# Cross-attention with column-normalised softmax, output projection, ReLU and residual

A Trainium2 kernel in Tile, and a series of changes to it. Each change is traced through the code, then its result is given.

The kernel loops over 32 batches, and within each batch over four query tiles per half, forming every large product from seven block products (`Seven`) that accumulate in PSUM banks of the pool `ps_m`. TensorE multiplies, VectorE combines blocks and reduces, ScalarE applies the exponential and bias copies, and GpSimd forms block sums and issues accumulating DMAs, while `nc.sync` loads and stores. The `InOrder` wrappers use `tc.issue_after` to keep the instructions that each of these four engines receives through them in code order, and Tile adds the semaphores and slot waits. The energies `e` and the block sums `et` have one slot each in pool `ep`, and `scratch` is the first tile of tag `et`. The tail of one batch's `Attention` is issued during the next batch, so the previous batch's `et` is still read there before the new one is written.

## The reference

~~~python
import numpy as np
import jax
import jax.numpy as jnp
def _softmax(x, axis=-1):
    return jax.nn.softmax(x, axis=axis)
def _gelu(x):
    return jax.nn.gelu(x, approximate=True)
def _silu(x):
    return jax.nn.silu(x)
def _sigmoid(x):
    return jax.nn.sigmoid(x)
def _layernorm(x, axis=-1, eps=1e-05):
    m = jnp.mean(x, axis=axis, keepdims=True)
    v = jnp.var(x, axis=axis, keepdims=True)
    return (x - m) / jnp.sqrt(v + eps)
def _scatter_add(tgt, idx, src, axis=0):
    return tgt.at[idx].add(src)
def _segment_sum(src, seg, n):
    return jax.ops.segment_sum(src, seg, n)
kernel_name = 'mk_xattn_seq_d1_seqx_r2_879c67'
def setup_inputs(seed: int=0):
    np.random.seed(seed)
    _w = jnp.asarray
    def _rec_inputs():
        import jax
        import jax.numpy as jnp
        _rk = jax.random.key(seed)
        x = 7.22e-05 + 1 * jax.random.normal(jax.random.fold_in(_rk, 1), (32, 256, 1024), jnp.float32)
        _lenS = 256 - jax.random.randint(jax.random.fold_in(_rk, 7), (32,), 0, max(1, 256 // 4) + 1, jnp.int32)
        _lenS2 = 256 - jax.random.randint(jax.random.fold_in(_rk, 8), (32,), 0, max(1, 256 // 4) + 1, jnp.int32)
        _ctx_2048P = jax.random.normal(jax.random.fold_in(_rk, 11), (32, 16, 1024), jnp.float32)
        _ctx_2048c = jax.random.dirichlet(jax.random.fold_in(_rk, 511), 0.3 * jnp.ones((16,), jnp.float32), (32, 256))
        _ctx_2048t = jnp.einsum('bsk,bkd->bsd', _ctx_2048c, _ctx_2048P)
        _ctx_2048t = _ctx_2048t * jax.lax.rsqrt(jnp.mean(jnp.square(_ctx_2048t)) + 1e-12) * 0.953939
        ctx_2048 = 4.13588e-05 + 0.999923 * (_ctx_2048t + 0.3 * jax.random.normal(jax.random.fold_in(_rk, 611), (32, 256, 1024), jnp.float32))
        return (x, ctx_2048)
    x, ctx_2048 = _rec_inputs()
    def _L0_xattn_setup():
        import jax, jax.numpy as jnp
        import numpy as np
        B, C, N = (8, 256, 1024)
        key = jax.random.key(seed)
        ks = jax.random.split(key, 7)
        s = 1.0 / np.sqrt(C)
        return {'x': jax.random.normal(ks[0], (B, C, N), dtype=jnp.float32), 'y': jax.random.normal(ks[1], (B, C, N), dtype=jnp.float32), 'w_qk': jax.random.normal(ks[2], (C, C), dtype=jnp.float32) * s, 'w_v': jax.random.normal(ks[3], (C, C), dtype=jnp.float32) * s, 'b_v': jax.random.normal(ks[4], (C,), dtype=jnp.float32) * s, 'w_t': jax.random.normal(ks[5], (C, C), dtype=jnp.float32) * s, 'b_t': jax.random.normal(ks[6], (C,), dtype=jnp.float32) * s}
    _L0_xattn_all = _L0_xattn_setup()
    _L0_xattn_in = {k: v for k, v in _L0_xattn_all.items() if k in ('w_qk', 'w_v', 'b_v', 'w_t', 'b_t')}
    del _L0_xattn_all
    return {'x': x, 'ctx_2048': ctx_2048, 'L0_xattn_w_qk': _L0_xattn_in['w_qk'], 'L0_xattn_w_v': _L0_xattn_in['w_v'], 'L0_xattn_b_v': _L0_xattn_in['b_v'], 'L0_xattn_w_t': _L0_xattn_in['w_t'], 'L0_xattn_b_t': _L0_xattn_in['b_t']}
def reference(x, ctx_2048, L0_xattn_w_qk, L0_xattn_w_v, L0_xattn_b_v, L0_xattn_w_t, L0_xattn_b_t):
    import jax
    import jax.numpy as jnp
    def _L0_xattn_ref(x, y, w_qk, w_v, b_v, w_t, b_t):
        import jax, jax.numpy as jnp
        import numpy as np
        B, C, N = (8, 256, 1024)
        x_q = jnp.einsum('oc,bcn->bno', w_qk, y)
        x_k = jnp.einsum('oc,bcn->bon', w_qk, x)
        x_v = jnp.einsum('oc,bcn->bon', w_v, x) + b_v[None, :, None]
        energy = jnp.einsum('bnc,bcm->bnm', x_q, x_k)
        attention = jax.nn.softmax(energy, axis=-1)
        attention = attention / (1e-07 + attention.sum(axis=1, keepdims=True))
        x_r = jnp.einsum('bcn,bnm->bcm', x_v, attention)
        x_r = jax.nn.relu(jnp.einsum('oc,bcn->bon', w_t, x - x_r) + b_t[None, :, None])
        return x + x_r
    x = _L0_xattn_ref(x, ctx_2048, L0_xattn_w_qk, L0_xattn_w_v, L0_xattn_b_v, L0_xattn_w_t, L0_xattn_b_t)
    return x
_drawn_inputs = setup_inputs
def setup_inputs(seed=0):
    import zlib
    import numpy as np
    out = dict(_drawn_inputs(seed))
    spreads = {}
    factors = {}
    for name, (base, spread) in spreads.items():
        noise = np.random.default_rng([zlib.crc32(name.encode()), seed]).standard_normal(out[name].shape)
        drawn = base * np.exp(spread * noise) if base else spread * noise
        out[name] = jnp.asarray(drawn.astype(out[name].dtype))
    for name, factor in factors.items():
        out[name] = (out[name] * factor).astype(out[name].dtype)
    return out
~~~

## The kernel

This version passes the check below.

~~~python
from contextlib import ExitStack, nullcontext
import concourse.bass as bass
import concourse.tile as tile
from concourse import mybir
from concourse.bass import ts
from concourse.masks import make_identity
from concourse._compat import with_exitstack
F32 = mybir.dt.float32
AF = mybir.ActivationFunctionType
ALU = mybir.AluOpType
AX = mybir.AxisListType
@with_exitstack
def kernel_body(
    ctx: ExitStack,
    tc: tile.TileContext,
    x: bass.AP,
    y: bass.AP,
    w_qk: bass.AP,
    w_v: bass.AP,
    b_v: bass.AP,
    w_t: bass.AP,
    b_t: bass.AP,
    out: bass.AP,
):
    nc = tc.nc
    B, C, N = x.shape
    P = 128
    KC = C // P
    NT = N // P
    MB = 512
    MH = N // MB
    HT = NT // 2
    EPS = 1e-7
    G32 = 32
    NG = P // G32
    NB = N // G32
    BIG = 3.0e38
    const = ctx.enter_context(tc.tile_pool(name="const", bufs=1))
    xp = ctx.enter_context(tc.tile_pool(name="xp", bufs=2))
    yp = ctx.enter_context(tc.tile_pool(name="yp", bufs=1))
    ps_m = ctx.enter_context(tc.tile_pool(name="ps_m", bufs=8, space=bass.MemoryType.PSUM))
    class InOrder:
        def __init__(self, engine):
            self.engine = engine
            self.last = None
        def __getattr__(self, name):
            def call(*args, **kwargs):
                behind = nullcontext() if self.last is None else tc.issue_after(self.last.ins)
                with behind:
                    self.last = getattr(self.engine, name)(*args, **kwargs)
                return self.last
            return call
    pe, dve, act, pool = (InOrder(g) for g in (nc.tensor, nc.vector, nc.scalar, nc.gpsimd))
    def bank(name):
        return ps_m.tile([P, MB], F32, tag="m", name=name)
    loaded = {}
    def load(tag, b, pieces=1):
        from_, p = (x, xp) if tag == "x" else (y, yp)
        to = p.tile([P, KC, N], F32, tag=tag, name=f"{tag}_{b}")
        from_ = from_[b].rearrange("(k p) n -> p k n", p=P)
        W = KC // pieces
        for j in range(pieces):
            nc.sync.dma_start(to[:, ts(j, W)], from_[:, ts(j, W)])
        loaded[tag, b] = to
    def quarters(from_):
        return from_.rearrange("(k p) (h n) -> p k h n", p=P, h=MH)
    def corners(from_):
        q = quarters(from_)[:, 0, 0, :]
        return bass.AP(
            tensor=q.tensor, offset=q.offset, ap=[q.ap[0], [P * N + MB, 2], q.ap[-1]]
        )
    def accumulate(into, from_):
        return pool.dma_start(into, from_, accum_op=ALU.add)
    ep = ctx.enter_context(tc.tile_pool(name="ep", bufs=1))
    scratch = ep.tile([P, 3, HT, MB], F32, tag="et", name="scratch").rearrange(
        "p j t m -> p (j t) m"
    )
    def room(j):
        return scratch[:, j, : KC * C].rearrange("p (k c) -> p k c", k=KC)
    wqk, wv, wt = room(0), room(1), room(2)
    ident = scratch[:, 3, :P]
    bv = scratch[:, 4, :KC].rearrange("p (k o) -> p k o", o=1)
    bt = const.tile([P, KC, 1], F32, name="bt")
    nbt = const.tile([P, KC, 1], F32, name="nbt")
    uc = const.tile([P, 1, C], F32, name="uc")
    nc.sync.dma_start(wqk, w_qk.rearrange("(k p) c -> p k c", p=P))
    load("x", 0, KC)
    nc.sync.dma_start(wt, w_t.rearrange("(k p) c -> p k c", p=P))
    nc.sync.dma_start(bv, b_v.rearrange("(k p o) -> p k o", p=P, o=1))
    nc.sync.dma_start(wv, w_v.rearrange("(k p) c -> p k c", p=P))
    nc.sync.dma_start(bt, b_t.rearrange("(k p o) -> p k o", p=P, o=1))
    load("y", 0)
    zeros = const.tile([P, MB], F32, name="zeros")
    few = const.tile([P, P], F32, name="few")
    dve.memset(few, 0.0)
    dve.memset(zeros, 0.0)
    parts = const.tile([P, NB, NG + 1], F32, name="parts")
    dve.memset(parts[:, :, NG], EPS)
    idle = bank("idle")
    for _ in range(8):
        pe.matmul(idle[:, :P], few, few, start=True, stop=True)
    make_identity(nc, ident)
    def lefts(name, ps, sign=1.0):
        w = const.tile([P, KC, C], F32, name=name)
        for k in range(KC):
            act.mul(w[:, k, :], ps[k][:, :C], sign)
        sums = const.tile([P, 4, P], F32, name=f"{name}s")
        s1, s2, s3, s4 = (sums[:, j] for j in range(4))
        def stt(out_, block, factor, other, op):
            dve.scalar_tensor_tensor(out_, block, factor * sign, other, ALU.mult, op)
        p11, p12, p21 = ps[0][:, :P], ps[1][:, :P], ps[0][:, P:C]
        a11, a12, a21, a22 = w[:, 0, :P], w[:, 1, :P], w[:, 0, P:], w[:, 1, P:]
        stt(s1, p21, 1.0, a22, ALU.subtract)
        stt(s3, p11, 1.0, a21, ALU.subtract)
        stt(s2, p11, -1.0, s1, ALU.add)
        stt(s4, p12, 1.0, s2, ALU.add)
        return w, (a11, a12, s4, a22, s1, s2, s3)
    pg = [bank(f"pg_{i}") for i in range(KC)]
    for i in range(KC):
        for k in range(KC):
            pe.matmul(
                pg[i][:, :C], wqk[:, k, ts(i, P)], wqk[:, k, :], start=(k == 0), stop=(k == KC - 1)
            )
    _, g_left = lefts("g", pg, -1.0)
    def turned_weights():
        pt = [bank(f"pt_{i}") for i in range(KC)]
        for i in range(KC):
            for k in range(KC):
                pe.transpose(pt[i][:, ts(k, P)], wt[:, k, ts(i, P)], ident)
        return lefts("wtT", pt)
    def value_weights(wtT):
        pw = [bank(f"pw_{i}") for i in range(KC)]
        for i in range(KC):
            for k in range(KC):
                pe.matmul(
                    pw[i][:, :C], wv[:, k, ts(i, P)], wtT[:, k, :], start=(k == 0), stop=(k == KC - 1)
                )
        return lefts("wvtT", pw, -1.0)[1]
    bvb = scratch[:, 6, : KC * P].rearrange("p (k c) -> p k c", k=KC)
    def spread_bias():
        for k in range(KC):
            act.activation(bvb[:, k, :], few, AF.Identity, bias=bv[:, k, :], scale=1.0)
    def value_bias(wtT):
        pb = bank("pb")
        for k in range(KC):
            pe.matmul(
                pb[:, :C], bvb[:, k, :], wtT[:, k, :], start=(k == 0), stop=(k == KC - 1)
            )
        act.mul(uc[:, 0, :], pb[:, :C], -1.0)
        act.mul(nbt[:, :, 0], bt[:, :, 0], -1.0)
    up = ctx.enter_context(tc.tile_pool(name="up", bufs=2))
    one = ctx.enter_context(tc.tile_pool(name="one", bufs=1))
    cp = ctx.enter_context(tc.tile_pool(name="cp", bufs=2))
    sp = ctx.enter_context(tc.tile_pool(name="sp", bufs=4))
    def temp(tag, name):
        return cp.tile([P, MB], F32, tag=tag, name=name)
    def matmul(into, lhs, rhs, onto=False):
        pe.matmul(into, lhs, rhs, start=not onto, stop=True, skip_group_check=onto)
    def summed(tag, b):
        p = up if tag == "x" else one
        s = p.tile([P, 4, MB], F32, tag=f"{tag}s", name=f"{tag}s_{b}")
        t1, t3, t4, t2 = (s[:, j] for j in range(4))
        to = loaded[tag, b]
        b11, b12 = to[:, 0, ts(0, MB)], to[:, 0, ts(1, MB)]
        b21, b22 = to[:, 1, ts(0, MB)], to[:, 1, ts(1, MB)]
        if b == 0:
            pool.tensor_tensor(t1, b11, b12, ALU.add)
            pool.tensor_tensor(t2, b22, t1, ALU.add)
            pool.tensor_tensor(t3, b12, b22, ALU.add)
            pool.tensor_tensor(t4, b21, t2, ALU.add)
            steps = []
        else:
            from_ = (x if tag == "x" else y)[b]
            q = quarters(from_)
            nc.sync.dma_start(s[:, :2], q[:, 0, 1:2, :].to_broadcast([P, 2, MB]))
            nc.sync.dma_start(s[:, 2:], q[:, 1])
            steps = [
                lambda: accumulate(s[:, :2], corners(from_)),
                lambda: accumulate(s[:, 2:], s[:, 0:1].to_broadcast([P, 2, MB])),
                lambda: accumulate(t4, q[:, 1, 1]),
            ]
        return (b11, b21, b22, t4, t1, t2, t3), steps
    class Seven:
        def __init__(self, name, b):
            self.name = name
            self.b = b
        def bank(self, j):
            return bank(f"p{self.name}{j}_{self.b}")
        def kept(self, p, tag):
            s = temp(tag, f"{self.name}{tag}_{self.b}")
            act.copy(s, p)
            return s
        def p1(self):
            self.one = self.bank(1)
            self.product(self.one, 1)
            self.p1s = self.kept(self.one, "p1s")
        def p5(self):
            self.two = self.bank(5)
            self.product(self.two, 5)
            self.p5s = self.kept(self.two, "p5s")
        def p2(self):
            self.three = self.bank(2)
            self.product(self.three, 2)
        def p6(self):
            self.product(self.one, 6, True)
            self.w = self.kept(self.one, "w")
        def p3(self):
            self.product(self.two, 3, True)
        def p7(self):
            self.product(self.one, 7, True)
        def p4(self):
            self.product(self.one, 4, True)
        def c11(self):
            self.combine(0, 0, self.three, self.p1s, ALU.add)
        def c12(self):
            self.combine(0, 1, self.two, self.w, ALU.subtract)
        def c22(self):
            self.combine(1, 1, self.p5s, self.one, ALU.subtract)
    class Keys(Seven):
        def __init__(self, b, xr):
            super().__init__("g", b)
            self.xr = xr
            self.gx = one.tile([P, KC, N], F32, tag="gx", name=f"gx_{b}")
        def product(self, into, j, onto=False):
            matmul(into, g_left[j - 1], self.xr[j - 1], onto)
        def block(self, i, h):
            return self.gx[:, i, ts(h, MB)]
        def combine(self, i, h, in0, in1, op):
            dve.tensor_tensor(self.block(i, h), in0, in1, op)
        def c21(self):
            act.copy(self.block(1, 0), self.one)
        def factors(self):
            a11, a12, a21, a22 = (self.block(i, h) for h, i in ((0, 0), (0, 1), (1, 0), (1, 1)))
            gt = one.tile([P, 4, MB], F32, tag="gt", name=f"gt_{self.b}")
            s1, s2, s3, s4 = (gt[:, j] for j in range(4))
            pool.tensor_tensor(s1, a21, a22, ALU.subtract)
            pool.tensor_tensor(s2, s1, a11, ALU.subtract)
            steps = [
                lambda: pool.tensor_tensor(s4, s2, a12, ALU.add),
                lambda: pool.tensor_tensor(s3, a11, a21, ALU.subtract),
            ]
            return (a11, a12, s4, a22, s1, s2, s3), steps
    class Values(Seven):
        def __init__(self, b, xr):
            super().__init__("u", b)
            self.xr = xr
            self.ut = up.tile([P, NT, C], F32, tag="ut", name=f"ut_{b}")
        def product(self, into, j, onto=False):
            for t in range(HT):
                pe.matmul(
                    into[:, ts(t, P)],
                    self.xr[j - 1][:, ts(t, P)],
                    u_left[j - 1],
                    start=(t == 0 and not onto),
                    stop=(t == HT - 1),
                    skip_group_check=True,
                )
        def tiles(self, p):
            return p.rearrange("p (t c) -> p t c", t=HT)
        def block(self, i, h):
            return self.ut[:, h * HT : h * HT + HT, ts(i, P)]
        def combine(self, i, h, in0, in1, op):
            dve.tensor_tensor(self.block(i, h), self.tiles(in0), self.tiles(in1), op)
        def c21(self):
            act.copy(self.block(1, 0), self.tiles(self.one))
        def bias(self):
            accumulate(self.ut, uc.to_broadcast([P, NT, C]))
        def factors(self):
            us = up.tile([P, 4, HT, P], F32, tag="us", name=f"us_{self.b}")
            s1, s2, s3, s4 = (us[:, j] for j in range(4))
            a11, a12, a21, a22 = (self.block(i, h) for i in range(2) for h in range(2))
            steps = [
                lambda: pool.tensor_tensor(s1, a21, a22, ALU.add),
                lambda: pool.tensor_tensor(s2, s1, a11, ALU.subtract),
                lambda: pool.tensor_tensor(s3, a11, a21, ALU.subtract),
                lambda: pool.tensor_tensor(s4, a12, s2, ALU.subtract),
            ]
            return (a11, a12, s4, a22, s1, s2, s3), steps
    class Energy(Seven):
        def __init__(self, b, t, lhs, rhs):
            super().__init__("e", f"{b}_{t}")
            self.t = t
            self.lhs, self.rhs = lhs, rhs
            self.ends = {}
        def product(self, into, j, onto=False):
            matmul(into, self.rhs[j - 1][:, ts(self.t, P)], self.lhs[j - 1], onto)
        def combine(self, i, h, in0, in1, op):
            n = h * HT + self.t
            nm = sp.tile([P, 1], F32, tag=f"nm{i}", name=f"nm_{self.b}_{h}_{i}")
            dve.tensor_tensor_reduce(
                out=e[:, n, ts(i, MB)],
                in0=in0 if h == 0 else in1,
                in1=in1 if h == 0 else in0,
                scale=1.0,
                scalar=self.ends.get(h, BIG if h == 0 else -BIG),
                op0=op,
                op1=ALU.min if h == 0 else ALU.max,
                accum_out=nm,
            )
            if (i, h) == (1, 1):
                bias = sp.tile([P, 1], F32, tag="bias", name=f"bias_{self.b}")
                dve.tensor_scalar(bias, nm, -1.0, None, ALU.mult)
                nm = bias
            self.ends[h] = nm
        def c21(self):
            self.combine(1, 0, self.one, zeros, ALU.add)
        def exp(self, h):
            n = h * HT + self.t
            rs = sp.tile([P, 1], F32, tag="rs", name=f"rs_{self.b}_{h}")
            act.activation(
                e[:, n, :], e[:, n, :], AF.Exp, bias=self.ends[h], scale=2.0 * h - 1.0, accum_out=rs
            )
            self.rs = rs
        def scale(self, h):
            n = h * HT + self.t
            ri = sp.tile([P, 1], F32, tag=f"ri{n}", name=f"ri_{self.b}_{h}")
            dve.reciprocal(ri, self.rs)
            scales[n] = ri
        def share(self, h):
            n = h * HT + self.t
            self.scale(h)
            dve.scalar_tensor_tensor(acc, e[:, n, :], scales[n], acc, ALU.mult, ALU.add)
    class Attention(Seven):
        def __init__(self, b, xr, ur):
            super().__init__("o", b)
            self.xr, self.ur = xr, ur
            self.left = []
            et = ep.tile([P, 3, HT, MB], F32, tag="et", name=f"et_{b}")
            self.b11, self.b12 = e[:, :HT, ts(0, MB)], e[:, :HT, ts(1, MB)]
            self.b21, self.b22 = e[:, HT:, ts(0, MB)], e[:, HT:, ts(1, MB)]
            self.t1, self.t2, self.t4 = (et[:, j] for j in range(3))
            self.t3 = self.t1
            self.er = self.b11, self.b21, self.b22, self.t4, self.t1, self.t2, self.t3
        def normal(self, half, h, part=None):
            tiles = range(half * HT, half * HT + HT)
            for n in tiles if part is None else tiles[2 * part : 2 * part + 2]:
                cols = e[:, n, ts(h, MB)]
                dve.scalar_tensor_tensor(
                    cols, cols, scales[n], rc[:, ts(h, MB)], ALU.mult, ALU.mult
                )
        def mix(self, out_, in0, in1, op, part=None):
            for j in range(HT // 2) if part is None else (part,):
                two = ts(j, 2)
                dve.tensor_tensor(out_[:, two], in0[:, two], in1[:, two], op)
        def xpart(self, into, j, onto=False):
            pe.matmul(
                into, t_left[j - 1], self.xr[j - 1], start=not onto, stop=False, skip_group_check=True
            )
        def epart(self, into, j, tiles=range(HT)):
            for t in tiles:
                pe.matmul(
                    into,
                    self.ur[j - 1][:, t],
                    self.er[j - 1][:, t],
                    start=False,
                    stop=(t == HT - 1),
                    skip_group_check=True,
                )
        def biased(self, p, tag, bias):
            s = temp(tag, f"o{tag}_{self.b}")
            act.activation(s, p, AF.Identity, bias=bias, scale=1.0)
            return s
        def store(self, i, h, ot):
            nc.sync.dma_start(out[self.b, ts(i, P), ts(h, MB)], ot)
        def combine(self, i, h, in0, in1, op):
            z = temp("z", f"z_{self.b}_{i}_{h}")
            dve.tensor_tensor(z, in0, in1, op)
            self.left.append((i, h, z))
        def put(self):
            i, h, z = self.left.pop(0)
            xt = loaded["x", self.b]
            dve.scalar_tensor_tensor(z, z, 0.0, xt[:, i, ts(h, MB)], ALU.max, ALU.add)
            self.store(i, h, z)
        def c21(self):
            z = temp("z", f"z_{self.b}_1_0")
            act.activation(z, self.one, AF.Relu, bias=bt[:, 1, :], scale=1.0)
            dve.tensor_tensor(z, z, loaded["x", self.b][:, 1, ts(0, MB)], ALU.add)
            self.store(1, 0, z)
        def begin(self):
            self.one, self.two, self.three = self.bank(1), self.bank(5), self.bank(2)
            self.xpart(self.one, 1)
            self.xpart(self.two, 5)
            self.xpart(self.three, 2)
        def run(self, u, before=None):
            self.normal(0, 0)
            self.normal(1, 0)
            for j in range(HT // 2):
                self.normal(0, 1, j)
                self.mix(self.t1, self.b11, self.b12, ALU.add, j)
            if u:
                u.c22()
            if before:
                before.put()
                before.c21()
            self.normal(1, 1)
            self.mix(self.t2, self.t1, self.b22, ALU.subtract)
            self.epart(self.one, 1)
            self.p1s = self.biased(self.one, "p1s", bt[:, 0, :])
            self.epart(self.three, 2)
            self.epart(self.two, 5)
            self.p5s = self.biased(self.two, "p5s", bt[:, 1, :])
            self.xpart(self.one, 6, True)
            if u:
                u.p4()
                u.c21()
                u.c11()
                u.c12()
            self.c11()
            self.put()
            self.xpart(self.two, 3, True)
            self.epart(self.two, 3, (0, 1))
            self.epart(self.one, 6)
            self.w = self.biased(self.one, "w", nbt[:, 0, :])
            self.mix(self.t3, self.b12, self.b22, ALU.subtract)
            self.mix(self.t4, self.b21, self.t2, ALU.subtract)
            self.epart(self.two, 3, (2,))
            if u:
                self.epart(self.two, 3, (3,))
                self.c12()
        def end(self):
            self.xpart(self.one, 4, True)
            self.epart(self.one, 4)
        def finish(self):
            xb = temp("op1s", f"xb_{self.b}")
            act.activation(
                xb, loaded["x", self.b][:, 1, ts(0, MB)], AF.Identity, bias=bt[:, 1, :], scale=1.0
            )
            self.xpart(self.one, 7, True)
            self.epart(self.one, 7)
            self.epart(self.two, 3, (3,))
            self.c22()
            self.put()
            self.c12()
            self.put()
            self.end()
            z = temp("z", f"z_{self.b}_1_0")
            dve.scalar_tensor_tensor(z, self.one, nbt[:, 1, :], xb, ALU.max, ALU.add)
            self.store(1, 0, z)
    def columns(b):
        dve.tensor_reduce(
            parts[:, :, 0],
            acc.rearrange("p (j r) -> p j r", r=G32),
            AX.X,
            ALU.add,
            apply_transpose=True,
        )
    def moved(out_, in_):
        dve.tensor_reduce(out_, in_.unsqueeze(2), AX.X, ALU.add)
    def inverse(b):
        sc = one.tile([P, NB, 1], F32, tag="sc", name=f"sc_{b}")
        s = sc[:, :, 0]
        for a in range(1, NG):
            moved(parts[:G32, :, a], parts[ts(a, G32), :, 0])
        dve.tensor_reduce(s[:G32], parts[:G32], AX.X, ALU.add)
        dve.reciprocal(s[:G32], s[:G32])
        moved(s[G32 : 2 * G32], s[:G32])
        moved(s[2 * G32 :], s[: 2 * G32])
        rc = one.tile([P, NB, G32], F32, tag="rc", name=f"rc_{b}")
        dve.transpose(rc.rearrange("p j r -> p (j r)"), sc.to_broadcast([P, NB, G32]))
        return rc.rearrange("p j r -> p (j r)")
    scales = {}
    load("x", 1)
    xr, _ = summed("x", 0)
    g = Keys(0, xr)
    g.p1()
    g.p5()
    g.p2()
    g.c11()
    g.p6()
    wtT, t_left = turned_weights()
    spread_bias()
    g.p3()
    g.c12()
    g.p7()
    g.c22()
    u_left = value_weights(wtT)
    g.p4()
    g.c21()
    rhs, _ = summed("y", 0)
    lhs, gsteps = g.factors()
    for step in gsteps:
        step()
    gsteps = []
    xn, xsteps = summed("x", 1)
    xsteps[0]()
    u = Values(0, xr)
    u.p1()
    u.p5()
    value_bias(wtT)
    u.p2()
    u.c11()
    u.p6()
    u.p3()
    u.c12()
    u.p7()
    u.c22()
    before = None
    for b in range(B):
        more = b + 1 < B
        pair = []
        for t in range(HT):
            now = Energy(b, t, lhs, rhs)
            pair.append(now)
            now.p1()
            if t > 0:
                pair[t - 1].exp(1)
            now.p5()
            if t == 0:
                if b == 0:
                    u.p4()
                    u.c21()
                    u.bias()
                    xsteps[1]()
                    xsteps[2]()
                elif more:
                    before.end()
                    before.c21()
                    load("x", b + 1)
                e = ep.tile([P, NT, N], F32, tag="e", name=f"e_{b}")
                acc = one.tile([P, N], F32, tag="acc", name=f"acc_{b}")
                ur, usteps = u.factors()
                for step in usteps[:1] + gsteps + usteps[1:]:
                    step()
            if t > 1:
                pair[t - 2].share(0)
            if t == 0:
                now.p6()
            now.p2()
            now.c11()
            if t == 1:
                pair[0].scale(1)
            if t > 1:
                pair[t - 1].share(1)
            if t > 0:
                now.p6()
            if t == 1:
                act.activation(acc, e[:, HT, :], AF.Copy, scale=scales[HT])
            if t > 0:
                pair[t - 1].p4()
                pair[t - 1].c21()
                pair[t - 1].exp(0)
            now.p3()
            now.c12()
            now.p7()
            now.c22()
            if more and b > 0:
                if t == 0:
                    xn, xsteps = summed("x", b + 1)
                else:
                    xsteps[t - 1]()
        last = pair[-1]
        if more:
            g = Keys(b + 1, xn)
            g.p1()
        last.exp(1)
        if more:
            g.p5()
        else:
            before.xpart(before.one, 7, True)
        pair[2].share(0)
        last.p4()
        last.c21()
        last.share(1)
        if more:
            load("y", b + 1)
            rhs, ysteps = summed("y", b + 1)
            g.p6()
        else:
            before.epart(before.one, 7)
        last.exp(0)
        if more:
            g.p2()
            g.c11()
            g.p3()
        else:
            now = Attention(b, xr, ur)
            now.begin()
        last.share(0)
        columns(b)
        if more:
            g.p7()
            g.c12()
            g.c22()
            un = Values(b + 1, xn)
            un.p1()
            un.p5()
            un.p2()
            un.p6()
        else:
            before.c22()
        rc = inverse(b)
        if more:
            un.p3()
            g.p4()
            g.c21()
            un.p7()
            lhs, gsteps = g.factors()
        if more:
            now = Attention(b, xr, ur)
            now.begin()
            ysteps[0]()
            now.run(un)
            if b + 2 < B:
                now.xpart(now.one, 7, True)
                now.epart(now.one, 7)
                now.c22()
                now.put()
            now.put()
            ysteps[1]()
            un.bias()
            ysteps[2]()
            before = now
            xr, u = xn, un
        else:
            before.end()
            now.run(None, before)
            now.finish()
_INS = [
    "x", "ctx_2048", "L0_xattn_w_qk", "L0_xattn_w_v", "L0_xattn_b_v", "L0_xattn_w_t", "L0_xattn_b_t",
]
_OUTS = [((32, 256, 1024), "float32")]
def kernel(**inputs):
    import numpy as _np
    import concourse.bacc as _bacc
    import concourse.tile as _tile
    from concourse import mybir as _mybir
    from concourse.bass_utils import run_bass_kernel_spmd as _run
    nc = _bacc.Bacc("TRN2", target_bir_lowering=False, num_devices=1)
    arrays, args = {}, []
    for name in _INS:
        a = _np.ascontiguousarray(inputs[name])
        arrays[f"in_{name}_dram"] = a
        args.append(nc.dram_tensor(f"in_{name}_dram", a.shape, _mybir.dt.from_np(a.dtype), kind="ExternalInput").ap())
    for i, (shape, dtype) in enumerate(_OUTS):
        dt = _mybir.dt.from_np(_np.dtype(dtype))
        args.append(nc.dram_tensor(f"out_{i}_dram", shape, dt, kind="ExternalOutput").ap())
    with _tile.TileContext(nc) as tc:
        kernel_body(tc, *args)
    r = _run(nc, [arrays], core_ids=[0])
    got = tuple(r.results[0][f"out_{i}_dram"] for i in range(len(_OUTS)))
    return got[0]
~~~

## The check

Each version is built for the chip and then run in the instruction-level simulator with its race detector on. The run must end, and the outputs must be finite and agree with the reference within bounds. A version can fail by a data race (a PSUM bank conflict among them), a semaphore race, a deadlock, NaN or inf, wrong values, a read of memory that it has not written, or a refusal by the build. The simulator fills memory that was never written with NaN and refuses most reads of bytes that still belong to an earlier tile. Tile gives a tile its slot at its first write; tiles of one tag take their slots in the order in which the code first writes them, while other ready work may be reordered; a deadlock over slots is found when the kernel is built.

## Change 1, to the kernel above

~~~diff
--- before.py
+++ after.py
@@ -391,13 +391,16 @@
                 u.c22()
             if before:
                 before.put()
-                before.c21()
             self.normal(1, 1)
             self.mix(self.t2, self.t1, self.b22, ALU.subtract)
             self.epart(self.one, 1)
             self.p1s = self.biased(self.one, "p1s", bt[:, 0, :])
             self.epart(self.three, 2)
-            self.epart(self.two, 5)
+            self.epart(self.two, 5, (0, 1))
+            if before:
+                before.epart(before.one, 4, (3,))
+                before.c21()
+            self.epart(self.two, 5, (2, 3))
             self.p5s = self.biased(self.two, "p5s", bt[:, 1, :])
             self.xpart(self.one, 6, True)
             if u:
@@ -417,9 +420,9 @@
             if u:
                 self.epart(self.two, 3, (3,))
                 self.c12()
-        def end(self):
+        def end(self, tiles=range(HT)):
             self.xpart(self.one, 4, True)
-            self.epart(self.one, 4)
+            self.epart(self.one, 4, tiles)
         def finish(self):
             xb = temp("op1s", f"xb_{self.b}")
             act.activation(
@@ -519,7 +522,8 @@
                 e = ep.tile([P, NT, N], F32, tag="e", name=f"e_{b}")
                 acc = one.tile([P, N], F32, tag="acc", name=f"acc_{b}")
                 ur, usteps = u.factors()
-                for step in usteps[:1] + gsteps + usteps[1:]:
+                first = 1 if more else 0
+                for step in usteps[:first] + gsteps + usteps[first:]:
                     step()
             if t > 1:
                 pair[t - 2].share(0)
@@ -612,7 +616,7 @@
             before = now
             xr, u = xn, un
         else:
-            before.end()
+            before.end((0, 1, 2))
             now.run(None, before)
             now.finish()
 _INS = [
~~~

In the last batch this change leaves tile 3 of the previous batch's product 4 to `run`, issues it with `before.c21()` inside `epart(self.two, 5)`, and puts all `gsteps` before `usteps`. Two things are to be checked: whether `before.one` holds the complete product 4 when `before.c21()` reads it, and whether the previous `et` can be released without waiting on instructions that need the new `et`.

`before.end((0, 1, 2))` issues `self.xpart(self.one, 4, True)` and tiles 0 to 2, and `run` issues `before.epart(before.one, 4, (3,))` directly ahead of `before.c21()`. All are matmuls onto one bank without a start flag, and `pe` keeps their order. Tiles 0 to 3 enter `before.one` once each, so the data that `c21` would read is complete.

Product 4 reads `self.er[3]`, the `t4` part of the previous `et`. Tag `et` has one slot. The new `et` is first written by `self.mix(self.t1, self.b11, self.b12, ALU.add, j)`, which must wait until every reader of the previous `et` has finished, the tile 3 matmul included.

That matmul stands behind `self.epart(self.two, 5, (0, 1))`, and the Trainium skill ("TensorE: Matmul & The Clock Gate") states that matmuls start in program order. Product 5 reads `self.er[4]`, the new `t1`. So the mix waits for the slot, the slot for tile 3, tile 3 for product 5, and product 5 for the mix. The Pool steps touch neither `et`.

Verdict: it deadlocks.

Result: the version deadlocked.

~~~text
DeadlockException: Deadlock detected!
Tile et_31_10670 (needed by I-10707, InstTensorTensor from kernel.py::50) is waiting for a slot of tag 'et' of pool 'ep' (bufs=1); all of that tag's slots are held by et_30_10436.
If the tiles on a line above must be live at the same time, raise bufs= for their tag or give some of them another tag.
  line 641, in kernel: with _tile.TileContext(nc) as tc:
~~~

## Change 2, to the kernel above

~~~diff
--- before.py
+++ after.py
@@ -397,7 +397,11 @@
             self.epart(self.one, 1)
             self.p1s = self.biased(self.one, "p1s", bt[:, 0, :])
             self.epart(self.three, 2)
-            self.epart(self.two, 5)
+            self.epart(self.two, 5, (0, 1))
+            if before:
+                before.epart(before.one, 4, (3,))
+                before.c21()
+            self.epart(self.two, 5, (2, 3))
             self.p5s = self.biased(self.two, "p5s", bt[:, 1, :])
             self.xpart(self.one, 6, True)
             if u:
@@ -519,7 +523,8 @@
                 e = ep.tile([P, NT, N], F32, tag="e", name=f"e_{b}")
                 acc = one.tile([P, N], F32, tag="acc", name=f"acc_{b}")
                 ur, usteps = u.factors()
-                for step in usteps[:1] + gsteps + usteps[1:]:
+                first = 1 if more else 0
+                for step in usteps[:first] + gsteps + usteps[first:]:
                     step()
             if t > 1:
                 pair[t - 2].share(0)
~~~

This change splits `epart(self.two, 5)` in `run`, placing `before.epart(before.one, 4, (3,))` and a `before.c21()` between the halves, and runs all `gsteps` before `usteps` in the last batch. Two things are to be checked: whether the previous batch's `et` can be released before the new `et` is first written, and whether each tile of product 4 enters `before.one` exactly once before `c21` stores it.

Tag `et` in pool `ep` has `bufs=1`, and the last batch's `et` is first written by `self.mix(self.t1, self.b11, self.b12, ALU.add, j)` in `run`. The added `before.epart(before.one, 4, (3,))` reads `before.er[3]`, which lies in the previous `et`, so that tile keeps the slot until this matmul ends. On `pe`, an `InOrder` queue, the matmul follows `self.epart(self.two, 5, (0, 1))`, whose operand `self.er[4]` is the new `t1`. Product 5 waits for the mix, the mix for the only slot, the slot for the added matmul, and the added matmul for product 5. The circle is closed at the build.

`before.end()` is unchanged and already issues all four tiles of product 4. The added call counts tile 3 a second time, since a matmul without a start flag adds where the bits are set (the Trainium skill, "PSUM — Partial Sum Buffer"). The first `before.c21()` also remains, so a second one would store that wrong sum over the right one. This second fault concerns values, and the build stops before any exist.

Verdict: it deadlocks.

Result: the version deadlocked.

~~~text
DeadlockException: Deadlock detected!
Tile et_31_10670 (needed by I-10708, InstTensorTensor from kernel.py::50) is waiting for a slot of tag 'et' of pool 'ep' (bufs=1); all of that tag's slots are held by et_30_10436.
If the tiles on a line above must be live at the same time, raise bufs= for their tag or give some of them another tag.
  line 642, in kernel: with _tile.TileContext(nc) as tc:
~~~

## Change 3, to the kernel above

~~~diff
--- before.py
+++ after.py
@@ -519,7 +519,8 @@
                 e = ep.tile([P, NT, N], F32, tag="e", name=f"e_{b}")
                 acc = one.tile([P, N], F32, tag="acc", name=f"acc_{b}")
                 ur, usteps = u.factors()
-                for step in usteps[:1] + gsteps + usteps[1:]:
+                first = 1 if more else 0
+                for step in usteps[:first] + gsteps + usteps[first:]:
                     step()
             if t > 1:
                 pair[t - 2].share(0)
~~~

In the last batch this change issues all of `gsteps` on the Pool queue before any of `usteps`, while earlier batches keep their order. Two things are to be checked: whether every step still runs once, after the steps whose results it reads, and whether the new Pool order lets `gt` and `us` be written without a cycle of waits through their readers and slots.

`more` is false only for `b` = 31, where `first` is 0 and the list becomes the two `gsteps` followed by the four `usteps`: six calls, each once. The `gsteps` read `s2` of `gt`, written directly in `Keys.factors` during batch 30, and blocks of `gx` completed there by `g.c21()`. The `usteps` keep their own order, `s1`, `s2`, `s3`, `s4`, and touch only `us` and `ut`, which `un.bias()` completed in batch 30. Neither list reads what the other writes, so every input precedes its use.

`gt` has one slot, which batch 31's tile already took at the direct write of `s1` in `factors`; the `gsteps` only fill two more quarters. Their readers, `now.p3()` and `now.p7()`, come later in the code. `us` has two slots, so the first of the `usteps` waits for batch 29's `us`. Products 3, 5 and 6 read that one in `run`, and product 7 right after it because 29 + 2 < 32, all within batch 29.

Every wait of the six steps therefore points at earlier code, and the moved pair waits on no `us`. No circle can form.

Verdict: it passes the check.

Result: the version passed the check.

## Change 4, on top of change 3

This one passes the check and is taken as given; a later change starts from it.

~~~diff
--- before.py
+++ after.py
@@ -417,9 +417,9 @@
             if u:
                 self.epart(self.two, 3, (3,))
                 self.c12()
-        def end(self):
+        def end(self, tiles=range(HT)):
             self.xpart(self.one, 4, True)
-            self.epart(self.one, 4)
+            self.epart(self.one, 4, tiles)
         def finish(self):
             xb = temp("op1s", f"xb_{self.b}")
             act.activation(
~~~

## Change 5, to the kernel above

~~~diff
--- before.py
+++ after.py
@@ -82,7 +82,8 @@
     bv = scratch[:, 4, :KC].rearrange("p (k o) -> p k o", o=1)
     bt = const.tile([P, KC, 1], F32, name="bt")
     nbt = const.tile([P, KC, 1], F32, name="nbt")
-    uc = const.tile([P, 1, C], F32, name="uc")
+    bu = const.tile([P, KC, 1], F32, name="bu")
+    nbu = const.tile([P, KC, 1], F32, name="nbu")
     nc.sync.dma_start(wqk, w_qk.rearrange("(k p) c -> p k c", p=P))
     load("x", 0, KC)
     nc.sync.dma_start(wt, w_t.rearrange("(k p) c -> p k c", p=P))
@@ -94,6 +95,7 @@
     few = const.tile([P, P], F32, name="few")
     dve.memset(few, 0.0)
     dve.memset(zeros, 0.0)
+    behind = const.tile([P, 1], F32, name="behind")
     parts = const.tile([P, NB, NG + 1], F32, name="parts")
     dve.memset(parts[:, :, NG], EPS)
     idle = bank("idle")
@@ -136,17 +138,19 @@
                     pw[i][:, :C], wv[:, k, ts(i, P)], wtT[:, k, :], start=(k == 0), stop=(k == KC - 1)
                 )
         return lefts("wvtT", pw, -1.0)[1]
-    bvb = scratch[:, 6, : KC * P].rearrange("p (k c) -> p k c", k=KC)
-    def spread_bias():
-        for k in range(KC):
-            act.activation(bvb[:, k, :], few, AF.Identity, bias=bv[:, k, :], scale=1.0)
     def value_bias(wtT):
         pb = bank("pb")
-        for k in range(KC):
-            pe.matmul(
-                pb[:, :C], bvb[:, k, :], wtT[:, k, :], start=(k == 0), stop=(k == KC - 1)
-            )
-        act.mul(uc[:, 0, :], pb[:, :C], -1.0)
+        for i in range(KC):
+            for k in range(KC):
+                pe.matmul(
+                    pb[:, i : i + 1],
+                    wtT[:, k, ts(i, P)],
+                    bv[:, k, :],
+                    start=(k == 0),
+                    stop=(k == KC - 1),
+                )
+        act.mul(nbu[:, :, 0], pb[:, :KC], 1.0)
+        act.mul(bu[:, :, 0], pb[:, :KC], -1.0)
         act.mul(nbt[:, :, 0], bt[:, :, 0], -1.0)
     up = ctx.enter_context(tc.tile_pool(name="up", bufs=2))
     one = ctx.enter_context(tc.tile_pool(name="one", bufs=1))
@@ -244,29 +248,35 @@
         def __init__(self, b, xr):
             super().__init__("u", b)
             self.xr = xr
-            self.ut = up.tile([P, NT, C], F32, tag="ut", name=f"ut_{b}")
+            self.ut = up.tile([P, KC, MH, MB], F32, tag="ut", name=f"ut_{b}")
         def product(self, into, j, onto=False):
-            for t in range(HT):
-                pe.matmul(
-                    into[:, ts(t, P)],
-                    self.xr[j - 1][:, ts(t, P)],
-                    u_left[j - 1],
-                    start=(t == 0 and not onto),
-                    stop=(t == HT - 1),
-                    skip_group_check=True,
-                )
-        def tiles(self, p):
-            return p.rearrange("p (t c) -> p t c", t=HT)
+            matmul(into, u_left[j - 1], self.xr[j - 1], onto)
+        def bias(self, tag):
+            return {"p1s": bu[:, 0, :], "w": nbu[:, 0, :], "p5s": bu[:, 1, :]}[tag]
+        def kept(self, p, tag):
+            s = temp(tag, f"u{tag}_{self.b}")
+            act.activation(s, p, AF.Identity, bias=self.bias(tag), scale=1.0)
+            return s
         def block(self, i, h):
-            return self.ut[:, h * HT : h * HT + HT, ts(i, P)]
+            return self.ut[:, i, h]
         def combine(self, i, h, in0, in1, op):
-            dve.tensor_tensor(self.block(i, h), self.tiles(in0), self.tiles(in1), op)
+            dve.tensor_tensor(self.block(i, h), in0, in1, op)
         def c21(self):
-            act.copy(self.block(1, 0), self.tiles(self.one))
-        def bias(self):
-            accumulate(self.ut, uc.to_broadcast([P, NT, C]))
+            act.activation(self.block(1, 0), self.one, AF.Identity, bias=bu[:, 1, :], scale=1.0)
+        def turn(self):
+            turned = one.tile([P, KC * MH, NG, P], F32, tag="turned", name=f"turned_{self.b}")
+            for i in range(KC):
+                for h in range(MH):
+                    dve.transpose(
+                        turned[:, i * MH + h].rearrange("p g (c t) -> p g t c", t=HT),
+                        self.block(i, h).rearrange("p (g k t) -> p g t k", g=NG, t=HT),
+                    )
+            to = self.ut.rearrange("p i h (a c) -> p (i h) a c", a=NG)
+            for a in range(NG):
+                for g in range(NG):
+                    nc.sync.dma_start(to[ts(g, G32), :, a, :], turned[ts(a, G32), :, g, :])
         def factors(self):
-            us = up.tile([P, 4, HT, P], F32, tag="us", name=f"us_{self.b}")
+            us = up.tile([P, 4, MB], F32, tag="us", name=f"us_{self.b}")
             s1, s2, s3, s4 = (us[:, j] for j in range(4))
             a11, a12, a21, a22 = (self.block(i, h) for i in range(2) for h in range(2))
             steps = [
@@ -275,7 +285,10 @@
                 lambda: pool.tensor_tensor(s3, a11, a21, ALU.subtract),
                 lambda: pool.tensor_tensor(s4, a12, s2, ALU.subtract),
             ]
-            return (a11, a12, s4, a22, s1, s2, s3), steps
+            return [
+                f.rearrange("p (c t) -> p t c", t=HT)
+                for f in (a11, a12, s4, a22, s1, s2, s3)
+            ], steps
     class Energy(Seven):
         def __init__(self, b, t, lhs, rhs):
             super().__init__("e", f"{b}_{t}")
@@ -468,12 +481,12 @@
     g.c11()
     g.p6()
     wtT, t_left = turned_weights()
-    spread_bias()
     g.p3()
     g.c12()
     g.p7()
     g.c22()
     u_left = value_weights(wtT)
+    value_bias(wtT)
     g.p4()
     g.c21()
     rhs, _ = summed("y", 0)
@@ -486,7 +499,6 @@
     u = Values(0, xr)
     u.p1()
     u.p5()
-    value_bias(wtT)
     u.p2()
     u.c11()
     u.p6()
@@ -509,7 +521,7 @@
                 if b == 0:
                     u.p4()
                     u.c21()
-                    u.bias()
+                    u.turn()
                     xsteps[1]()
                     xsteps[2]()
                 elif more:
@@ -519,7 +531,9 @@
                 e = ep.tile([P, NT, N], F32, tag="e", name=f"e_{b}")
                 acc = one.tile([P, N], F32, tag="acc", name=f"acc_{b}")
                 ur, usteps = u.factors()
-                for step in usteps[:1] + gsteps + usteps[1:]:
+                if before is not None:
+                    pool.tensor_copy(behind, before.t4[:, HT - 1, :1])
+                for step in gsteps + usteps:
                     step()
             if t > 1:
                 pair[t - 2].share(0)
@@ -607,7 +621,6 @@
                 now.put()
             now.put()
             ysteps[1]()
-            un.bias()
             ysteps[2]()
             before = now
             xr, u = xn, un
~~~

This change computes values untransposed, adds their bias through `bu` and `nbu`, adds `turn` to transpose `ut` through `turned` and DMAs, and reorders the Pool steps behind a copy into `behind`. Two things are to be checked: whether `turn`'s blocks and DMAs give the layout that `factors` rearranges, and whether every batch's `ut` is in that layout when `factors` and `epart` read it.

`block(i, h)` has channels on partitions and 512 positions along the row. `"p (g k t) -> p g t k"` picks position 128g + 4k + t. VectorE transposes in 32×32 blocks (the Trainium skill, "VectorE: DVE Perf Modes"), so channel 32a + c lands on partition 32a + k of `turned`, and the 16 DMAs carry it to partition 32g + k, column 4(32a + c) + t. With `"p (c t) -> p t c"`, tile t then holds position 4p + t on partition p, channels along the row. That agrees with `factors`, but `Energy.product` takes `ts(self.t, P)`, so row p of `e` in tile t is query 128t + p.

`u.turn()` stands only under `if b == 0`. The later tiles come from `un`, on which no `turn` is called. Batches 1 to 31 therefore reach `epart` with channels on partitions, and the contraction over partitions multiplies channel p by attention row p. The value blocks `self.ur[j - 1][:, t]` are 128×128 either way, so nothing refuses it, and these outputs are finite and wrong.

Batch 0 is turned but suffers from the row order: 4p + t equals 128t + p for only 2 of 512 rows in a half.

Verdict: it gives wrong values.

Result: the version gave wrong values.

~~~text
output 0 (32, 256, 1024): relative error 5.221e-01 (under 2e-2 is asked for); farthest at (5, 54, 13): -1.9335756301879883 for 4.574425220489502
~~~

## Change 6, on top of change 4

~~~diff
--- before.py
+++ after.py
@@ -391,13 +391,16 @@
                 u.c22()
             if before:
                 before.put()
-                before.c21()
             self.normal(1, 1)
             self.mix(self.t2, self.t1, self.b22, ALU.subtract)
             self.epart(self.one, 1)
             self.p1s = self.biased(self.one, "p1s", bt[:, 0, :])
             self.epart(self.three, 2)
-            self.epart(self.two, 5)
+            self.epart(self.two, 5, (0, 1))
+            if before:
+                before.epart(before.one, 4, (3,))
+                before.c21()
+            self.epart(self.two, 5, (2, 3))
             self.p5s = self.biased(self.two, "p5s", bt[:, 1, :])
             self.xpart(self.one, 6, True)
             if u:
@@ -608,7 +611,6 @@
                 now.put()
             now.put()
             ysteps[1]()
-            un.bias()
             ysteps[2]()
             before = now
             xr, u = xn, un
~~~

This change moves `before.c21()` in `run` between two halves of `epart(self.two, 5)`, preceded by `before.epart(before.one, 4, (3,))`, and removes `un.bias()`. Two things are to be checked: whether every batch's `ut` contains the value bias before its products use it, and whether the added read of the previous `et` fits both that slot's release and a single count of tile 3 in `before.one`.

`bias` adds `uc` into `ut` by an accumulating DMA. Batch 0 gets it from `u.bias()`, and batches 1 to 31 got it from `un.bias()`, which is now gone. No other line adds `uc`, so 31 batches would multiply values that lack the bias. That is a fault of values.

The added `before.epart(before.one, 4, (3,))` reads `before.er[3]`, the `t4` of the previous `et`, and tag `et` has one slot. The new `et` is first written by `self.mix(self.t1, self.b11, self.b12, ALU.add, j)` on `dve`. That mix needs the slot, so it waits for the added matmul. On `pe` the added matmul is held behind `self.epart(self.two, 5, (0, 1))`, which reads `self.er[4]`, the new `t1`, and so waits for the mix. Mix, slot, added matmul and product 5 form a closed circle.

`before.end()` still uses the default `range(HT)`, so tile 3 would also be counted twice in `before.one`. Both value faults would need a run, while the circle over `et` already stops the build.

Verdict: it deadlocks.

Result: the version deadlocked.

~~~text
DeadlockException: Deadlock detected!
Tile et_31_10639 (needed by I-10677, InstTensorTensor from kernel.py::50) is waiting for a slot of tag 'et' of pool 'ep' (bufs=1); all of that tag's slots are held by et_30_10406.
If the tiles on a line above must be live at the same time, raise bufs= for their tag or give some of them another tag.
  line 640, in kernel: with _tile.TileContext(nc) as tc:
~~~
